# A change to a kernel

A Trainium2 kernel in raw Bass. Each change is traced through the code before it is run; then its result is given, and at the end why.

## The inputs

From the reference program:

~~~python
kernel_name = 'mk_xattn_ffn_d2_seqx_r8_b9f777'
~~~

The reference program's inputs, by name, type and shape:

~~~text
x: float32 [4, 256, 128]
ctx_1024: float32 [4, 256, 128]
L0_xattn_w_cq: float32 [128]
L0_xattn_b_cq: float32 []
L0_xattn_w_c: float32 [128]
L0_xattn_b_c: float32 []
L0_xattn_w_q: float32 [128]
L0_xattn_b_q: float32 []
L0_xattn_W_l: float32 [128, 512]
L0_xattn_b_l: float32 [128]
L0_ffn_Wg: float32 [128, 8]
L0_ffn_W1: float32 [8, 128, 256]
L0_ffn_W2: float32 [8, 128, 256]
L0_ffn_W3: float32 [8, 256, 128]
L1_xattn_W_q: float32 [128, 128]
L1_xattn_W_k: float32 [128, 128]
L1_xattn_W_v: float32 [128, 128]
L1_xattn_W_o: float32 [128, 128]
L1_xattn_b_o: float32 [128]
L1_ffn_kernel: bfloat16 [128, 128]
L1_ffn_input_scale: float32 [1]
L1_ffn_kernel_scale: float32 [1]
L1_ffn_bias: bfloat16 [128]
~~~

## The kernel

This version passes the check below. Parts that the changes do not touch are left out, as marked.

~~~python
import concourse.bass as bass
from concourse import mybir
from contextlib import ExitStack
P = 128
BATCH, SEQ = 4, 256
TOK = BATCH * SEQ
NT = TOK // P
TPB = SEQ // P
HALF = TOK // 2
TPH = NT // 2
E, HID = 8, 256
HB = HID // P
HALVES = ((0, TPH), (TPH, NT))
CHUNKS = ((0, TPH), (TPH, NT - TPB), (NT - TPB, NT))
UNITS = 2 * E
HEADS, HD = 16, 8
HPG = 4
G = HEADS // HPG
QUAD = 32
SHIFT_ROW = 24
# ... lines 21 to 23 left out
C_AQ, C_AK, C_ONE, C_IOTA, C_ID = 0, 1, 2, 3, 3 + E
C_ZERO = C_IOTA
N_CONST = C_ID + P
S_WCQ, S_WQ, S_WC, S_B, S_SIN, S_SK, N_SMALL = 0, 1, 2, 3, 6, 7, 8
def build(nc, x_d, ctx_d, ctxT_d, small_d, const_d, wl_d, bl_d, wg_d, w12_d, w3_d,
          wq_d, wk_d, wv_d, wo_d, bo_d, fk_d, fb_d, rw_d, out_d):
    fp32, r32 = mybir.dt.float32, mybir.dt.float32r
# ... lines 31 to 36 left out
    with stack:
        def sb(name, shape, dt=fp32):
            return stack.enter_context(nc.sbuf_tensor(name, shape, dt))
        def sem(name):
            return stack.enter_context(nc.semaphore(name))
        def plain(ap):
            return ap.bitcast(fp32)
        const = sb("const", [P, N_CONST])
        small = sb("small", [P, N_SMALL])
        ident = const[:, C_ID:C_ID + P]
# ... lines 47 to 50 left out
        wg = sb("wg", [P, E])
        wgs = sb("wgs", [P, 2, E], r32)
        raw = sb("raw", [P, E * 2 * HID + E * HB * P])
        w12raw = raw[:, 0:E * 2 * HID].rearrange("p (e c) -> p e c", e=E)
        w3raw = raw[:, E * 2 * HID:].rearrange("p (e c) -> p e c", e=E)
# ... lines 56 to 62 stand in the diff
        wo = sb("wo", [P, P])
        bo = sb("bo", [1, P])
        ones = sb("ones", [1, P])
# ... lines 66 to 69 left out
        xT = sb("xT", [P, 2, TOK], r32)
# ... lines 71 to 94 left out
        logit = sb("logit", [P, NT, E])
        top = sb("top", [P, NT, 8])
        topi = sb("topi", [P, NT, 8], u32)
        topf = sb("topf", [P, NT, 2])
        gap = sb("gap", [P, 4, NT])
        route = sb("route", [P, 3, NT, E])
# ... lines 101 to 107 stand in the diff
        tanhs = att_flat[:, 0:TOK].rearrange("p (k t) -> p k t", k=HB)
        gated = att_flat[:, TOK:2 * TOK].rearrange("p (k t) -> p k t", k=HB)
        hid = attT[:, 0:2, :, :].rearrange("p a b c -> p a (b c)")
        hids = sb("hids", [P, 2, 2, HB, HALF], r32)
        vall = sb("vall", [P, NT, P])
        vones = sb("vones", [P, TPB, HEADS, QUAD])
        wx_flat = wx[:, :, :, :].rearrange("p e s c -> p (e s c)")
        km = wx_flat[:, 0:G * HPG * SEQ].rearrange("p (g h k) -> p g h k", g=G, h=HPG)
# ... lines 116 to 142 left out
        pair = [stack.enter_context(nc.psum_tensor(f"banks{i}{i + 1}", [P, 1024], fp32)) for i in (3, 5)]
        bk = [lone[i] if i in lone else pair[(i - 3) // 2][:, 512 * ((i - 3) % 2):512 * ((i - 3) % 2 + 1)]
              for i in range(8)]
        names = """
          ld_x ld_ctx ld_par ld_w ld_att stored setup ident16_s v_zero km_zero w12_hi w12_lo w3_hi w3_lo ctx_hi
          ctx_lo wqk_hi wqk_lo wg_hi wg_lo v_ps v_ev bl_added st1 ag1 ve1 rs1 ln1 st2 ag2 ve2 rs2 ln2 st3 ag3
# ... lines 149 to 160 stand in the diff
            sp.dma_start(xs[:, :, :], x_d).then_inc(S["ld_x"], 16)
            sp.dma_start(ctxT[:, :], ctxT_d).then_inc(S["ld_ctx"], 16)
            sp.dma_start(ctx[:, :, :], ctx_d).then_inc(S["ld_ctx"], 16)
# ... lines 164 to 200 stand in the diff
                else:
                    sp.wait_ge(S["out_s"], c // 2 + 1)
                sp.dma_start(out_d[:, slice(*span), :], res[:, slice(*span), :]).then_inc(S["stored"], 16)
            sp.wait_ge(S["stored"], 16 * len(CHUNKS))
        @block.gpsimd
        def _(pool):
# ... lines 207 to 212 left out
            def inverse_deviation(n, part, span):
                tiles = slice(*span)
                pool.wait_ge(S[f"ag{n}"], span[1])
                pool.tensor_scalar(vpe[:, tiles], mv[:, tiles, 1], EPS, None, ALU.add).then_inc(S[f"ve{n}"], 1)
                pool.wait_ge(S[f"ve{n}"], part + 1)
                pool.tensor_tensor(rstd[:, tiles], vpe[:, tiles], expo[:, tiles], ALU.pow).then_inc(S[f"rs{n}"], 1)
                pool.wait_ge(S[f"rs{n}"], part + 1)
# ... lines 220 to 222 left out
            def w12_lo(*experts):
                for e in experts:
                    pool.wait_ge(S["w12_hi"], e + 1)
                    pool.tensor_tensor(w12[:, e, 1, :], w12raw[:, e, :], plain(w12[:, e, 0, :]), ALU.subtract)\
                        .then_inc(S["w12_lo"], 1)
# ... lines 228 to 232 left out
            for e in range(0, E, 2):
                pool.wait_ge(S["w3_hi"], e // 2 + 1)
                pool.tensor_tensor(w3[:, e:e + 2, 1, :], w3raw[:, e:e + 2, :], plain(w3[:, e:e + 2, 0, :]),
                                   ALU.subtract).then_inc(S["w3_lo"], 1)
            pool.wait_ge(S["ctx_hi"], 1)
            pool.tensor_tensor(ctxTs[:, 1, :], ctxT[:, :], plain(ctxTs[:, 0, :]), ALU.subtract)\
                .then_inc(S["ctx_lo"], 1)
            def hidden_lo(n, p, first):
                for k in range(HB):
                    pool.wait_ge(S["hid_hi"], HB * n + k + 1)
                    if not first:
# ... lines 244 to 270 stand in the diff
                pool.wait_ge(S["v_ev"], 2)
                src = vall[:, TPB * b:TPB * (b + 1), :] if isinstance(b, int) else vall[:, bass.ds(TPB * b, TPB), :]
                pool.tensor_copy(vones[:, :, :, 0:HD], src.rearrange("p t (h d) -> p t h d", h=HEADS))\
                    .then_inc(S["v_s"], 1)
                pool.wait_ge(S["v_s"], b + 1)
            def masked_keys(m, g, first):
                pool.wait_ge(S["ks_s"], m + 1)
                if not first:
                    pool.wait_ge(S["s2_ps"], 2 * (m - 3))
                for j in range(2, HPG):
                    rows = slice(QUAD * j, QUAD * (j + 1))
                    pool.tensor_tensor(km[rows, g, j, :], ks[rows, g % 2, :],
                                       const[rows, C_ZERO:C_ZERO + 1].broadcast_to([QUAD, SEQ]), ALU.add)\
                        .then_inc(S["km_pool"], 1)
                    pool.wait_ge(S["km_pool"], 2 * m + j - 1)
            def pool_batch(b, first, last):
                for g in range(G):
                    if g == 1 and not first:
# ... lines 289 to 299 stand in the diff
                pool_batch(b, False, False)
            pool_batch(BATCH - 1, False, True)
            inverse_deviation(4, 0, CHUNKS[0])
            inverse_deviation(4, 1, CHUNKS[1])
            cols = slice(0, CHUNKS[0][1] * P)
            pool.wait_ge(S["f_s"], 4)
            pool.tensor_tensor(fq[:, cols], fv[:, cols], fe[:, cols], ALU.add).then_inc(S["r_pool"], 1)
            inverse_deviation(4, 2, CHUNKS[2])
            pool.wait_ge(S["r_pool"], 1)
            pool.tensor_tensor(fq[:, cols], fq[:, cols], fe[:, cols], ALU.subtract).then_inc(S["q_pool"], 1)
            cols, tiles, n = slice(CHUNKS[1][0] * P, CHUNKS[1][1] * P), slice(*CHUNKS[1]), CHUNKS[1][1] - CHUNKS[1][0]
            pool.wait_ge(S["y_s"], 2)
            pool.tensor_tensor(yz[:, cols].rearrange("p (t d) -> p t d", t=n),
                               yb[:, cols].rearrange("p (t d) -> p t d", t=n),
                               fb[:, :].unsqueeze(1).broadcast_to([P, n, P]), ALU.add).then_inc(S["yz_pool"], 1)
            pool.wait_ge(S["yz_pool"], 1)
            pool.tensor_tensor(res[:, tiles, :], xs[:, tiles, :], yz[:, cols].rearrange("p (t d) -> p t d", t=n),
                               ALU.add).then_inc(S["out_pool"], 1)
        @block.scalar
        def _(act):
            act.dma_start(const[:, :], const_d).then_inc(S["ld_par"], 16)
# ... lines 321 to 323 left out
            for dst, src in ((wqkraw[:, 0, :], wq_d), (wqkraw[:, 1, :], wk_d), (wv[:, :], wv_d),
                             (wo[:, :], wo_d), (bo[:, :], bo_d), (fk[:, :], fk_d), (fb[:, :], fb_d)):
                act.dma_start(dst, src).then_inc(S["ld_att"], 16)
            act.wait_ge(S["ld_par"], 80)
            act.copy(ident16[:, :], ident).then_inc(S["ident16_s"], 1)
            for h in range(2):
# ... lines 330 to 333 left out
                act.copy(cT[:, cols], bk[h][:, :]).then_inc(S["cT_ev"], 1)
            def w12_hi(*experts):
                act.wait_ge(S["ld_w"], 32)
                for e in experts:
                    act.copy(w12[:, e, 0, :], w12raw[:, e, :]).then_inc(S["w12_hi"], 1)
            def row_exp(b):
                act.wait_ge(S["row_max"], b // 2 + 1)
                c0 = (b % 2) * SEQ
# ... lines 342 to 346 left out
            for t in range(NT):
                act.wait_ge(S["s_max"], t // TPB + 1)
                c0 = (t % TPB) * SEQ
# ... lines 350 to 363 left out
            def query_context(h):
                act.wait_ge(S["c2q_ps"], h + 1)
                act.copy(c2qT[:, h * HALF:(h + 1) * HALF], bk[h][:, :]).then_inc(S["c2q_ev"], 1)
            query_context(0)
            act.wait_ge(S["bcol_ps"], 1)
            act.copy(bcol[:, :], bk[7][:, 16:16 + NT]).then_inc(S["bcol_ev"], 1)
# ... lines 370 to 375 left out
            act.copy(q2c[:, :], bk[7][:, 32:32 + BATCH]).then_inc(S["q2c_ev"], 1)
            w12_hi(5, 6, 7)
            for e in range(0, E, 2):
                act.copy(w3[:, e:e + 2, 0, :], w3raw[:, e:e + 2, :]).then_inc(S["w3_hi"], 1)
            for h in range(2):
                act.wait_ge(S["v_ps"], h + 1)
                act.copy(vall[:, h * TPH:(h + 1) * TPH, :], bk[6 + h][:, :]).then_inc(S["v_ev"], 1)
            act.copy(ctxTs[:, 0, :], ctxT[:, :]).then_inc(S["ctx_hi"], 1)
            for h in range(2):
                act.wait_ge(S["xT_ps"], h + 1)
                act.copy(xT[:, 0, h * HALF:(h + 1) * HALF], bk[4 + h][:, :]).then_inc(S["xT_hi"], 1)
            def gates(n, first):
                for k in range(HB):
                    act.wait_ge(S["uv_ps"], HB * n + k + 1)
                    if not first:
                        act.wait_ge(S["gate_s"], HB * (n - 1) + k + 1)
                    act.activation(tanhs[:, k, :], bk[2 * k][:, :], ACT.Tanh, scale=0.5).then_inc(S["tanh_s"], 1)
            def hidden_hi(n, p, early):
                for k in range(HB):
                    act.wait_ge(S["hid_s"], HB * n + k + 1)
                    if not early:
                        act.wait_ge(S["y_ps"], n - 1)
                    act.copy(hids[:, p, 0, k, :], hid[:, k, :]).then_inc(S["hid_hi"], 1)
            gates(0, True)
            for h in range(2):
                act.wait_ge(S["logitT_ps"], h + 1)
                act.copy(logitT[:, h * HALF:(h + 1) * HALF], bk[4 + 3 * h][0:E, :]).then_inc(S["logitT_ev"], 1)
            hidden_hi(0, 0, True)
            act.copy(wqk[:, 0, :, :], wqkraw[:, :, :]).then_inc(S["wqk_hi"], 1)
            act.wait_ge(S["gap_s"], 1)
            act.activation(gap[:, 1, :], gap[:, 0, :], ACT.Exp).then_inc(S["gap_exp"], 1)
            gates(1, False)
            for h in range(2):
# ... lines 409 to 425 stand in the diff
                act.copy(hiQ.bitcast(r32), bk[0][:, 0:SEQ]).then_inc(S["q_hi"], 1)
            def keys_hi(m):
                if not (isinstance(m, int) and m == 0):
                    act.wait_ge(S["ks_s"], m)
                act.activation(hiK.bitcast(r32), bk[0][:, SEQ:2 * SEQ], ACT.Identity,
                               bias=const[:, C_ONE:C_ONE + 1]).then_inc(S["k_hi"], 1)
            def proj_hi(m):
                act.wait_ge(S["proj_ps"], m + 1)
                queries_hi(m)
                keys_hi(m)
            def masked_keys(m, g, first):
                act.wait_ge(S["ks_s"], m + 1)
                if not first:
                    act.wait_ge(S["s2_ps"], 2 * (m - 3))
                for j in range(2):
                    rows = slice(QUAD * j, QUAD * (j + 1))
                    ins = act.copy(km[rows, g, j, :], ks[rows, g % 2, :])
                ins.then_inc(S["km_act"], 1)
# ... lines 444 to 449 left out
            def o_copy(m, g, bank=7):
                act.wait_ge(S["pv_ps"], m + 1)
                act.copy(os_[:, g, :], bk[bank][:, SEQ:2 * SEQ]).then_inc(S["o_ev"], 1)
            def act_batch(b, first, last):
                for g in range(G):
                    m = G * b + g
                    ahead = not (last and g >= 2)
                    if not first or g >= 2:
                        o_copy(m - 2, (g - 2) % G)
# ... lines 459 to 487 stand in the diff
                act_batch(b, False, False)
            act_batch(BATCH - 1, False, True)
            def chunk_norm(c):
# ... lines 491 to 508 left out
            def chunk_turned(c):
# ... lines 510 to 512 left out
                act.copy(xqT[:, cols], bk[c][:, 0:n].bitcast(bf16)).then_inc(S["fT_ev"], 1)
# ... lines 514 to 522 left out
            act.copy(aoT[:, :], bk[7][:, 0:SEQ]).then_inc(S["aoT_ev"], 1)
# ... lines 524 to 534 left out
        def _(dve):
# ... lines 536 to 544 left out
            def scaled(n, part, span, out=xn):
                dve.wait_ge(S[f"ag{n}"], span[1])
                dve.wait_ge(S[f"rs{n}"], part + 1)
                for t in range(*span):
                    dve.tensor_scalar(out[:, t, :], xs[:, t, :], mv[:, t, 0:1], rstd[:, t:t + 1],
                                      ALU.subtract, ALU.mult).then_inc(S[f"ln{n}"], 1)
# ... lines 551 to 637 left out
            def routing():
                dve.wait_ge(S["logit_ps"], 1)
                dve.tensor_copy(logit[:, :, :], bk[7][:, 0:NT * E].rearrange("p (t e) -> p t e", t=NT))\
                    .then_inc(S["logit_ev"], 1)
                dve.wait_ge(S["logit_ev"], 1)
                for t in range(NT):
                    dve.max(top[:, t, :], logit[:, t, :]).then_inc(S["top_s"], 1)
                for t in range(NT):
                    dve.wait_ge(S["top_s"], t + 1)
                    dve.max_index(topi[:, t, :], top[:, t, :], logit[:, t, :]).then_inc(S["topi_s"], 1)
                dve.wait_ge(S["top_s"], NT)
                dve.tensor_tensor(gap[:, 0, :], top[:, :, 1], top[:, :, 0], ALU.subtract).then_inc(S["gap_s"], 1)
                dve.wait_ge(S["topi_s"], NT)
                dve.tensor_copy(topf[:, :, :], topi[:, :, 0:2]).then_inc(S["route_s"], 1)
                dve.wait_ge(S["gap_exp"], 1)
                dve.tensor_scalar(gap[:, 2, :], gap[:, 1, :], 1.0, 2.0, ALU.add, ALU.mult).then_inc(S["route_s"], 1)
                dve.wait_ge(S["route_s"], 2)
                dve.reciprocal(gap[:, 2, :], gap[:, 2, :]).then_inc(S["route_s"], 1)
                dve.wait_ge(S["route_s"], 3)
                dve.tensor_tensor(gap[:, 3, :], gap[:, 1, :], gap[:, 2, :], ALU.mult).then_inc(S["route_s"], 1)
                iota = const[:, C_IOTA:C_IOTA + E].unsqueeze(1).broadcast_to([P, NT, E])
                for r in range(2):
                    dve.wait_ge(S["route_s"], 4)
                    dve.tensor_tensor(route[:, r, :, :], iota, topf[:, :, r:r + 1].broadcast_to([P, NT, E]),
                                      ALU.is_equal).then_inc(S["route_s"], 1)
                for r in range(2):
                    dve.wait_ge(S["route_s"], 5 + r)
                    dve.tensor_tensor(route[:, r, :, :], route[:, r, :, :],
                                      gap[:, 2 + r, :].unsqueeze(2).broadcast_to([P, NT, E]), ALU.mult)\
                        .then_inc(S["route_s"], 1)
                dve.wait_ge(S["route_s"], 8)
                dve.tensor_tensor(rw[:, :, :], route[:, 0, :, :], route[:, 1, :, :], ALU.add).then_inc(S["route_s"], 1)
            def hidden(n, first):
                for k in range(HB):
                    dve.wait_ge(S["tanh_s"], HB * n + k + 1)
                    if not first:
                        dve.wait_ge(S["hid_s"], HB * (n - 1) + k + 1)
                    dve.scalar_tensor_tensor(gated[:, k, :], tanhs[:, k, :], 1.0, bk[2 * k][:, :],
                                             ALU.add, ALU.mult).then_inc(S["gate_s"], 1)
                    dve.wait_ge(S["gate_s"], HB * n + k + 1)
                    if not first:
# ... lines 679 to 703 stand in the diff
                dve.tensor_tensor(xs[:, tiles, :], xs[:, tiles, :],
                                  bk[6 + h][:, :].rearrange("p (t d) -> p t d", t=TPH), ALU.add)\
# ... lines 706 to 715 stand in the diff
                dve.wait_ge(S["k_hi"], m + 1)
                if not first:
                    dve.wait_ge(S["s1_ps"], 4 * (m - 3))
                    dve.wait_ge(S["qa_s"], m - 3)
                dve.scalar_tensor_tensor(qs[:, g, :], hiQ, const[:, C_AQ:C_AQ + 1],
                                         bk[0][:, 0:SEQ], ALU.mult, ALU.add).then_inc(S["qs_s"], 1)
            def stack_keys(m, g, first):
                dve.wait_ge(S["k_hi"], m + 1)
                if not first or g >= 2:
                    dve.wait_ge(S["km_act"], m - 1)
                    dve.wait_ge(S["km_pool"], 2 * (m - 1))
                dve.scalar_tensor_tensor(ks[:, g % 2, :], hiK, const[:, C_AK:C_AK + 1],
                                         bk[0][:, SEQ:2 * SEQ], ALU.mult, ALU.add).then_inc(S["ks_s"], 1)
            def maxima(m, g, pieces, first):
                for r in pieces:
                    dve.wait_ge(S["s1_ps"], 4 * m + r + 1)
                    if not first:
                        dve.wait_ge(S["mT_ps"], m - 1)
                    c0 = SHIFT_ROW + 2 * QUAD * (r % 2)
                    dve.tensor_reduce(negm[:, g % 2, r // 2, c0:c0 + QUAD + 1:QUAD],
                                      bk[1 + r % 2][:, :].rearrange("p (h k) -> p h k", h=2),
                                      AX.X, ALU.max, negate=True).then_inc(S["s1_max"], 1)
            def shifted(m, g, first):
# ... lines 739 to 742 left out
                dve.tensor_tensor(qa[:, g, :], bk[2][:, 0:SEQ], plain(qs[:, g, :]), ALU.add).then_inc(S["qa_s"], 1)
            def normalise(b, t):
# ... lines 745 to 747 left out
                dve.reciprocal(den[:, t, :, :].unsqueeze(3), heads[:, :, :, HD:HD + 1]).then_inc(S["den_s"], 1)
                dve.wait_ge(S["den_s"], 2 * b + t + 1)
                dve.tensor_tensor(ao[:, t, :].rearrange("p (g h d) -> p g h d", g=G, h=HPG),
                                  heads[:, :, :, 0:HD], den[:, t, :, :].unsqueeze(3).broadcast_to([P, G, HPG, HD]),
                                  ALU.mult).then_inc(S["ao_s"], 1)
            def add_attention(b, tiles):
                dve.wait_ge(S["wo_ps"], b + 1)
                dve.tensor_tensor(xs[:, tiles, :], xs[:, tiles, :],
                                  bk[7][:, 0:SEQ].rearrange("p (t d) -> p t d", t=TPB), ALU.add)\
                    .then_inc(S["x3_s"], 1)
            def dve_batch(b, first, last):
                for g in range(G):
                    m = G * b + g
                    more = not (last and g == G - 1)
                    ahead = not (last and g >= 2)
# ... lines 763 to 768 stand in the diff
                    if more:
                        maxima(m + 1, (g + 1) % G, (1, 2), first and g == 0)
                    if g == 1 and not first:
                        normalise(b - 1, 0)
                    if more:
                        maxima(m + 1, (g + 1) % G, (3,), first and g == 0)
                    if g == 1 and not first:
                        normalise(b - 1, 1)
# ... lines 777 to 800 stand in the diff
            dve_batch(BATCH - 1, False, True)
            def chunk_out(c):
                cols = slice(CHUNKS[c][0] * P, CHUNKS[c][1] * P)
                tiles = slice(*CHUNKS[c])
                n = CHUNKS[c][1] - CHUNKS[c][0]
                dve.wait_ge(S["y_s"], c + 1)
                dve.tensor_tensor(yz[:, cols].rearrange("p (t d) -> p t d", t=n),
                                  yb[:, cols].rearrange("p (t d) -> p t d", t=n),
                                  fb[:, :].unsqueeze(1).broadcast_to([P, n, P]), ALU.add).then_inc(S["yz_s"], 1)
                dve.wait_ge(S["yz_s"], c // 2 + 1)
                dve.tensor_tensor(res[:, tiles, :], xs[:, tiles, :], yz[:, cols].rearrange("p (t d) -> p t d", t=n),
                                  ALU.add).then_inc(S["out_s"], 1)
# ... lines 813 to 846 left out
        def _(pe):
            def three(out, w, x, start, stop):
                pe.matmul(out, w[0], x[0], start=start, stop=False)
                pe.matmul(out, w[0], x[1], start=False, stop=False)
                return pe.matmul(out, w[1], x[0], start=False, stop=stop)
            def turn(ln, out, bank, h):
                for t in range(TPH):
                    pe.wait_ge(S[ln], h * TPH + t + 1)
                    ins = pe.transpose(bk[bank][:, t * P:(t + 1) * P], xn[:, h * TPH + t, :], ident)
                ins.then_inc(S[out], 1)
# ... lines 857 to 943 left out
            def logits():
                pe.wait_ge(S["wg_lo"], 1)
                for h in range(2):
                    cols = slice(h * HALF, (h + 1) * HALF)
                    ins = three(bk[4 + 3 * h][0:E, :], (wgs[:, 0, :], wgs[:, 1, :]), (xT[:, 0, cols], xT[:, 1, cols]),
                                True, True)
                    ins.then_inc(S["logitT_ps"], 1)
            def logits_turned():
                pe.wait_ge(S["logitT_ev"], 2)
                for tile in range(NT):
# ... lines 954 to 1011 stand in the diff
                    pe.wait_ge(S["qs_s"], m)
                if late is not None:
                    pe.wait_ge(S["ao_s"], late)
                cols = slice(b * SEQ, (b + 1) * SEQ) if isinstance(b, int) else bass.ds(SEQ * b, SEQ)
                src = (xT, ctxTs)[a]
                ins = three(bk[0][:, a * SEQ:(a + 1) * SEQ],
                            (wqk[:, 0, a, g * P:(g + 1) * P], wqk[:, 1, a, g * P:(g + 1) * P]),
                            (src[:, 0, cols], src[:, 1, cols]), True, True)
                if a == 1 and early:
                    ins.then_inc(S["early_ps"], 1)
                elif a == 1 or early:
                    ins.then_inc(S["proj_ps"], 1)
            def scores(m, g, r, first):
# ... lines 1025 to 1033 left out
                t, pair = r // 2, r % 2
# ... lines 1035 to 1078 left out
                ins.then_inc(S["wo_ps"], 1)
            def pe_batch(b, first, last):
                for g in range(G):
# ... lines 1082 to 1087 stand in the diff
                        scores(m + 1, (g + 1) % G, 1, False)
                        scores(m + 1, (g + 1) % G, 2, False)
                    if g == 1 and not first:
                        pe.wait_ge(S["o_ev"], G * b)
                        pe.wait_ge(S["ks_s"], m + 3)
# ... lines 1093 to 1107 left out
                    if not (last and g >= 1):
                        project(m + 3, (g + 3) % G, b + (g + 3) // G, 0, TPB * b - 1 if g == 1 and not first else None)
                    if not (last and g >= 2):
                        scores(m + 2, (g + 2) % G, 0, False)
                    if not (last and g >= 1):
                        project(m + 3, (g + 3) % G, b + (g + 3) // G, 1)
                    if g == 1 and not first:
                        pe.wait_ge(S["ao_s"], TPB * b)
                    if g == 2 and not first:
# ... lines 1117 to 1146 stand in the diff
                pe_batch(b, False, False)
            pe_batch(BATCH - 1, False, True)
            outputs(G * BATCH - 1, G - 1, BATCH - 1, False, 2)
# ... lines 1150 to 1155 left out
            def chunk_turn(c):
                pe.wait_ge(S["xq_s"], c + 2)
                for t in range(*CHUNKS[c]):
                    c0 = (t - CHUNKS[c][0]) * P // 2
# ... lines 1160 to 1162 left out
            def chunk_product(c):
                pe.wait_ge(S["fT_ev"], c + 1)
                for t in range(*CHUNKS[c]):
                    c0 = (t - CHUNKS[c][0]) * P
# ... lines 1167 to 1173 left out
def kernel(**inputs):
# ... lines 1175 to 1187 left out
    const = np.zeros((P, N_CONST), np.float32)
# ... lines 1189 to 1212 left out
    routing = nc.dram_tensor("routing", (E, TOK), mybir.dt.float32, kind="Internal").ap()
# ... lines 1214 to 1216 left out
~~~

## The check

Each version is built for the chip and then run in the instruction-level simulator with its race detector on. The run must end, and the outputs must be finite and agree with the reference within bounds. A version can fail by a data race, a semaphore race, a deadlock, NaN or inf, wrong values, a read of memory that it has not written, or a refusal by the build. The simulator fills memory that was never written with NaN and refuses most reads of bytes that still belong to an earlier tile. The race detector takes semaphore waits and drains, with what follows from them, as order. Queue order serves between TensorE's matmuls and transposes, except in the row-tile case below; on another engine it does not order a compute instruction's write after an earlier compute instruction's read, whatever the distance. It also counts as data races, when nothing orders them, two engines on one PSUM bank and 32-partition quadrant, reads included; two matmuls from different row tiles of one tiling mode into one bank and quadrant; and two Pool instructions in which different Q7 cores both read or both write the same 16 partitions, the cores being counted from each operand's start partition. A wait on an engine's compute instruction covers its earlier compute instructions. Most reads of SBUF or PSUM bytes last written under another tensor's name are refused, padding included.

## Change 1, to the kernel above

~~~diff
--- before.py
+++ after.py
@@ -56,7 +56,6 @@
         WX = 2 * HID + HB * P
         wx = sb("wx", [P, E, 2, WX], r32)
         w12, w3 = wx[:, :, :, 0:2 * HID], wx[:, :, :, 2 * HID:WX]
-        wxs = sb("wxs", [P, 2, 2, WX], r32)
         wqkraw = sb("wqkraw", [P, 2, G * P])
         wqk = sb("wqk", [P, 2, 2, G * P], r32)
         wv = sb("wv", [P, P])
@@ -101,7 +100,7 @@
         rw = sb("rw", [P, NT, E])
         rwT = sb("rwT", [E, TOK])
         logitT = rwT
-        rwb = sb("rwb", [P, 2, TOK])
+        rwb = sb("rwb", [P, E, HALF])
         accT = cpT
         yw = ccT[:, :].rearrange("p (u t) -> p u t", u=2)
         att_flat = att[:, :, :].rearrange("p t q -> p (t q)")
@@ -149,12 +148,14 @@
           ve3 rs3 ln3 st4 ag4 ve4 rs4 ln4 ln4_act cT_ps cT_ev cpT_ev cw_ps s_ps s_max s_exp s_rinv s_norm aT_ps
           aT_ev c2q_ps c2q_ev cc_ev bsum_s cv_s row_ps row_max row_exp row_inv bcol_ps bcol_ev q2c_ps q2c_ev
           w14_s z_ps z_add xT_ps xT_hi xT_lo logitT_ps logitT_ev logit_ps logit_ev top_s topi_s gap_s gap_exp
-          route_s w12_in0 w12_in1 w3_in0 w3_in1 rwT_ps rwT_ev rw_out rwb0 rwb1 uv_ps tanh_s gate_s hid_s hid_hi
+          route_s rwT_ps rwT_ev rw_out rwb00 rwb01 rwb02 rwb03 rwb10 rwb11 rwb12 rwb13 uv_ps tanh_s gate_s hid_s hid_hi
           hid_lo y_ps y_w y_acc accT_ps moe_s x3T_ps x3T_hi x3T_lo early_ps proj_ps q_hi k_hi qs_s ks_s km_act
           km_pool s1_ps s1_max mT_ps qa_s s2_ps p_s v_s pv_ps o_ev oT_ps den_s ao_s aoT_ps aoT_ev wo_ps x3_s
           rs_s kv_s kovf_s fv_s q_s ovf_s f_s r_s r_pool q_pool nmr_s yz_pool out_pool xq_s fT_ps fT_ev f_ps y_s
           yz_s out_s""".split()
         S = {n: sem(n) for n in names}
+        def added(n):
+            return n - n // E
         block = stack.enter_context(nc.Block())
         @block.sync
         def _(sp):
@@ -164,37 +165,17 @@
             sp.dma_start(wl[:, :, :], wl_d).then_inc(S["ld_par"], 16)
             sp.dma_start(w12raw, w12_d).then_inc(S["ld_w"], 16)
             sp.dma_start(w3raw, w3_d).then_inc(S["ld_w"], 16)
-            def stage(e, parity, what, used):
-                if used:
-                    sp.wait_ge(S[used[0]], used[1])
-                c0, c1 = (0, 2 * HID) if what == "w12" else (2 * HID, WX)
-                src = wx[:, e:e + 1, :, c0:c1] if isinstance(e, int) else wx[:, bass.ds(e, 1), :, c0:c1]
-                sp.dma_start(plain(wxs[:, parity:parity + 1, :, c0:c1]), plain(src))\
-                    .then_inc(S[f"{what}_in{parity}"], 16)
-            def spread(e, parity, reused):
-                if reused:
-                    sp.wait_ge(S["y_w"], 2 * (e - 1))
-                src = rw_d[e:e + 1, :] if isinstance(e, int) else rw_d[bass.ds(e, 1), :]
-                sp.dma_start(rwb[:, parity, :], src.broadcast_to([P, TOK])).then_inc(S[f"rwb{parity}"], 16)
-            sp.wait_ge(S["w12_lo"], 2)
-            for parity in range(2):
-                stage(parity, parity, "w12", None)
-            sp.wait_ge(S["w3_lo"], 1)
-            for parity in range(2):
-                stage(parity, parity, "w3", None)
+            def spread(h, q):
+                src = rw_d[2 * q:2 * q + 2, h * HALF:(h + 1) * HALF].unsqueeze(0).broadcast_to([P, 2, HALF])
+                sp.dma_start(rwb[:, 2 * q:2 * q + 2, :], src).then_inc(S[f"rwb{h}{q}"], 16)
             sp.wait_ge(S["rwT_ev"], 2)
             sp.dma_start(rw_d, rwT[:, :]).then_inc(S["rw_out"], 16)
             sp.wait_ge(S["rw_out"], 16)
-            spread(0, 0, False)
-            spread(1, 1, False)
-            sp.wait_ge(S["w12_lo"], E)
-            sp.wait_ge(S["w3_lo"], E // 2)
-            with sp.Fori(1, E // 2) as i:
-                for parity in range(2):
-                    e = 2 * i + parity
-                    stage(e, parity, "w12", ("uv_ps", 2 * HB * (e - 1)))
-                    spread(e, parity, True)
-                    stage(e, parity, "w3", ("y_ps", 2 * (e - 1)))
+            for q in range(E // 2):
+                spread(0, q)
+            for q in range(E // 2):
+                sp.wait_ge(S["y_w"], 2 * q + 2)
+                spread(1, q)
             for c, span in enumerate(CHUNKS):
                 if c == 1:
                     sp.wait_ge(S["out_pool"], 1)
@@ -244,27 +225,25 @@
                         pool.wait_ge(S["y_ps"], n - 1)
                     pool.tensor_tensor(hids[:, p, 1, k, :], hid[:, k, :], plain(hids[:, p, 0, k, :]),
                                        ALU.subtract).then_inc(S["hid_lo"], 1)
-            def accumulate(n, p, first):
+            def accumulate(n):
                 pool.wait_ge(S["y_w"], n + 1)
-                cols = slice(p * HALF, (p + 1) * HALF)
-                if first:
-                    pool.tensor_copy(accT[:, cols], yw[:, p, :]).then_inc(S["y_acc"], 1)
-                else:
-                    pool.wait_ge(S["y_acc"], n - 1)
-                    pool.tensor_tensor(accT[:, cols], accT[:, cols], yw[:, p, :], ALU.add)\
-                        .then_inc(S["y_acc"], 1)
+                h = n // E
+                if n % E > 1:
+                    pool.wait_ge(S["y_acc"], added(n) - 1)
+                cols = slice(h * HALF, (h + 1) * HALF)
+                pool.tensor_tensor(accT[:, cols], accT[:, cols], yw[:, n % 2, :], ALU.add).then_inc(S["y_acc"], 1)
             hidden_lo(0, 0, True)
             pool.wait_ge(S["wqk_hi"], 1)
             pool.tensor_tensor(wqk[:, 1, :, :], wqkraw[:, :, :], plain(wqk[:, 0, :, :]), ALU.subtract)\
                 .then_inc(S["wqk_lo"], 1)
-            for n in range(1, 4):
-                hidden_lo(n, n % 2, n < 2)
-            for n in range(2):
-                accumulate(n, n, True)
-            with pool.Fori(1, UNITS // 4) as i:
-                for j in range(4):
-                    hidden_lo(4 * i + j, j % 2, False)
-                    accumulate(4 * i + j - 2, j % 2, False)
+            hidden_lo(1, 1, True)
+            for n in range(2, UNITS):
+                hidden_lo(n, n % 2, False)
+                if (n - 2) % E:
+                    accumulate(n - 2)
+                if n == UNITS - 3:
+                    inverse_deviation(3, 0, HALVES[0])
+            accumulate(UNITS - 2)
             def values(b, first):
                 if not first:
                     pool.wait_ge(S["pv_ps"], G * b)
@@ -289,11 +268,10 @@
                         values(b, False)
                     if not (last and g >= 2):
                         masked_keys(G * b + g + 2, (g + 2) % G, first and g < 2)
-            inverse_deviation(3, 0, HALVES[0])
-            pool.wait_ge(S["km_zero"], 1)
-            for m in range(2):
-                masked_keys(m, m, True)
+            pool.wait_ge(S["km_zero"], G)
+            masked_keys(0, 0, True)
             inverse_deviation(3, 1, HALVES[1])
+            masked_keys(1, 1, True)
             values(0, True)
             pool_batch(0, True, False)
             with pool.Fori(1, BATCH - 1) as b:
@@ -409,17 +387,17 @@
                 act.wait_ge(S["rwT_ps"], h + 1)
                 act.copy(rwT[:, h * HALF:(h + 1) * HALF], bk[4 + h][0:E, :]).then_inc(S["rwT_ev"], 1)
             hidden_hi(1, 1, True)
-            gates(2, False)
-            hidden_hi(2, 0, False)
-            gates(3, False)
-            hidden_hi(3, 1, False)
-            with act.Fori(1, UNITS // 4) as i:
-                for j in range(4):
-                    gates(4 * i + j, False)
-                    hidden_hi(4 * i + j, j % 2, False)
+            for n in range(2, UNITS):
+                gates(n, False)
+                hidden_hi(n, n % 2, False)
+                if n >= UNITS - G:
+                    g = n - (UNITS - G)
+                    act.wait_ge(S["y_ps"], UNITS - G - 1)
+                    act.copy(wx_flat[:, g * HPG * SEQ:(g + 1) * HPG * SEQ],
+                             const[:, C_ZERO:C_ZERO + 1].broadcast_to([P, HPG * SEQ])).then_inc(S["km_zero"], 1)
             def norm_hi(h):
                 act.wait_ge(S["x3T_ps"], h + 1)
-                act.copy(xT[:, 0, h * HALF:(h + 1) * HALF], bk[3 + h][:, :]).then_inc(S["x3T_hi"], 1)
+                act.copy(xT[:, 0, h * HALF:(h + 1) * HALF], bk[6 + h][:, :]).then_inc(S["x3T_hi"], 1)
             def queries_hi(m):
                 if not (isinstance(m, int) and m == 0):
                     act.wait_ge(S["qs_s"], m)
@@ -459,29 +437,23 @@
                     if ahead:
                         masked_keys(m + 2, (g + 2) % G, first and g < 2)
                     exps(m, g, 0, first and g < 2)
+                    if g == 1 and first:
+                        norm_hi(1)
                     if g == 2 and not first:
                         act.wait_ge(S["aoT_ps"], b)
                         act.copy(aoT[:, :], bk[7][:, 0:SEQ]).then_inc(S["aoT_ev"], 1)
                     if not (last and g >= 1):
                         proj_hi(m + 3)
                     exps(m, g, 1, first and g < 2)
-            for parity in range(2):
-                act.wait_ge(S[f"w12_in{parity}"], 16 * E // 2)
-                act.wait_ge(S[f"w3_in{parity}"], 16 * E // 2)
-            act.copy(wx_flat[:, 0:G * HPG * SEQ], const[:, C_ZERO:C_ZERO + 1].broadcast_to([P, G * HPG * SEQ]))\
-                .then_inc(S["km_zero"], 1)
-            act.wait_ge(S["km_zero"], 1)
+            norm_hi(0)
             act.wait_ge(S["early_ps"], 1)
             keys_hi(0)
+            act.wait_ge(S["proj_ps"], 1)
+            queries_hi(0)
+            act.wait_ge(S["km_zero"], G)
             masked_keys(0, 0, True)
-            act.wait_ge(S["early_ps"], 2)
-            keys_hi(1)
-            norm_hi(0)
+            proj_hi(1)
             masked_keys(1, 1, True)
-            for m in range(2):
-                act.wait_ge(S["proj_ps"], m + 1)
-                queries_hi(m)
-            norm_hi(1)
             proj_hi(2)
             act_batch(0, True, False)
             with act.Fori(1, BATCH - 1) as b:
@@ -679,25 +651,17 @@
                         dve.wait_ge(S["hid_lo"], HB * (n - 1) + k + 1)
                     dve.tensor_tensor(hid[:, k, :], gated[:, k, :], bk[2 * k + 1][:, :], ALU.mult)\
                         .then_inc(S["hid_s"], 1)
-            def weigh(n, parity, pair, h, first):
+            def weigh(n):
+                h, e = n // E, n % E
                 dve.wait_ge(S["y_ps"], n + 1)
-                cols = slice(h * HALF, (h + 1) * HALF)
-                dve.wait_ge(S[f"rwb{parity}"], 16 * pair + 16)
-                if not first:
-                    dve.wait_ge(S["y_acc"], n - 1)
-                dve.tensor_tensor(yw[:, h, :], bk[4 + h][:, :], rwb[:, parity, cols], ALU.mult)\
-                    .then_inc(S["y_w"], 1)
-            hidden(0, True)
-            routing()
-            hidden(1, False)
-            hidden(2, False)
-            hidden(3, False)
-            for n in range(2):
-                weigh(n, 0, 0, n, True)
-            with dve.Fori(1, UNITS // 4) as i:
-                for j in range(4):
-                    hidden(4 * i + j, False)
-                    weigh(4 * i + j - 2, 1 - j // 2, i - 1 + j // 2, j % 2, False)
+                dve.wait_ge(S[f"rwb{h}{e // 2}"], 16)
+                if e == 0:
+                    out = accT[:, h * HALF:(h + 1) * HALF]
+                else:
+                    out = yw[:, n % 2, :]
+                    if n > 2:
+                        dve.wait_ge(S["y_acc"], added(n - 2))
+                dve.tensor_tensor(out, bk[4 + n % 2][:, :], rwb[:, e, :], ALU.mult).then_inc(S["y_w"], 1)
             def add_experts(h):
                 tiles = slice(h * TPH, (h + 1) * TPH)
                 dve.wait_ge(S["accT_ps"], h + 1)
@@ -706,10 +670,22 @@
                     .then_inc(S["moe_s"], 1)
             def sum_moments(h):
                 moments(3, HALVES[h], lambda t: dve.wait_ge(S["moe_s"], h + 1))
+            hidden(0, True)
+            routing()
+            hidden(1, False)
+            for n in range(2, UNITS):
+                hidden(n, False)
+                weigh(n - 2)
+                if n == UNITS - 4:
+                    add_experts(0)
+                if n == UNITS - 3:
+                    sum_moments(0)
+                if n == UNITS - 2:
+                    scaled(3, 0, HALVES[0])
             def norm_lo(h):
                 cols = slice(h * HALF, (h + 1) * HALF)
                 dve.wait_ge(S["x3T_hi"], h + 1)
-                dve.tensor_tensor(xT[:, 1, cols], bk[3 + h][:, :], plain(xT[:, 0, cols]), ALU.subtract)\
+                dve.tensor_tensor(xT[:, 1, cols], bk[6 + h][:, :], plain(xT[:, 0, cols]), ALU.subtract)\
                     .then_inc(S["x3T_lo"], 1)
             def stack_queries(m, g, first):
                 dve.wait_ge(S["q_hi"], m + 1)
@@ -763,6 +739,10 @@
                     if more:
                         maxima(m + 1, (g + 1) % G, (0,), first and g == 0)
                     shifted(m, g, first)
+                    if g == 0 and first:
+                        scaled(3, 1, HALVES[1])
+                    if g == 2 and first:
+                        norm_lo(1)
                     if ahead:
                         stack_queries(m + 2, (g + 2) % G, first and g < 2)
                         stack_keys(m + 2, (g + 2) % G, first and g < 2)
@@ -777,24 +757,19 @@
                     if g == 3 and not first:
                         tiles = bass.ds(TPB * (b - 1), TPB) if not last else slice(TPB * (b - 1), TPB * b)
                         add_attention(b - 1, tiles)
-            weigh(UNITS - 2, 1, E // 2 - 1, 0, False)
-            add_experts(0)
-            sum_moments(0)
-            weigh(UNITS - 1, 1, E // 2 - 1, 1, False)
+            norm_lo(0)
+            weigh(UNITS - 2)
+            stack_keys(0, 0, True)
+            weigh(UNITS - 1)
+            stack_queries(0, 0, True)
             dve.wait_ge(S["setup"], 1)
-            dve.wait_ge(S["km_zero"], 1)
-            stack_keys(0, 0, True)
-            scaled(3, 0, HALVES[0])
+            maxima(0, 0, range(1), True)
             add_experts(1)
+            maxima(0, 0, range(1, 2), True)
+            stack_queries(1, 1, True)
             stack_keys(1, 1, True)
-            norm_lo(0)
             sum_moments(1)
-            stack_queries(0, 0, True)
-            maxima(0, 0, range(2), True)
-            scaled(3, 1, HALVES[1])
-            stack_queries(1, 1, True)
             maxima(0, 0, range(2, 4), True)
-            norm_lo(1)
             dve_batch(0, True, False)
             with dve.Fori(1, BATCH - 1) as b:
                 dve_batch(b, False, False)
@@ -954,58 +929,62 @@
                     ins = pe.transpose(bk[7][:, tile * E:(tile + 1) * E], logitT[:, tile * P:(tile + 1) * P],
                                        ident[0:E, 0:E])
                 ins.then_inc(S["logit_ps"], 1)
-            def up(n, pair, parity, h, first, blocks=range(HB)):
-                if h == 0:
-                    pe.wait_ge(S[f"w12_in{parity}"], 16 * pair + 16)
+            def up(n, blocks=range(HB)):
+                h, e = n // E, n % E
+                pe.wait_ge(S["w12_lo"], e + 1)
                 cols = slice(h * HALF, (h + 1) * HALF)
                 x = (xT[:, 0, cols], xT[:, 1, cols])
                 for k in blocks:
                     for w, used in enumerate(("gate_s", "hid_s")):
-                        if not first:
+                        if n > 0:
                             pe.wait_ge(S[used], HB * (n - 1) + k + 1)
                         c0 = w * HID + k * P
-                        ins = three(bk[2 * k + w][:, :], (wxs[:, parity, 0, c0:c0 + P], wxs[:, parity, 1, c0:c0 + P]),
+                        ins = three(bk[2 * k + w][:, :], (w12[:, e, 0, c0:c0 + P], w12[:, e, 1, c0:c0 + P]),
                                     x, True, True)
                     ins.then_inc(S["uv_ps"], 1)
-            def down(n, pair, parity, h, first):
-                pe.wait_ge(S[f"w3_in{parity}"], 16 * pair + 16)
+            def down(n):
+                e, p = n % E, n % 2
+                pe.wait_ge(S["w3_lo"], e // 2 + 1)
                 pe.wait_ge(S["hid_lo"], HB * (n + 1))
-                if not first:
+                if n > 1:
                     pe.wait_ge(S["y_w"], n - 1)
                 for k in range(HB):
-                    c0 = 2 * HID + k * P
-                    ins = three(bk[4 + h][:, :], (wxs[:, parity, 0, c0:c0 + P], wxs[:, parity, 1, c0:c0 + P]),
-                                (hids[:, h, 0, k, :], hids[:, h, 1, k, :]), k == 0, k == HB - 1)
+                    ins = three(bk[4 + p][:, :], (w3[:, e, 0, k * P:(k + 1) * P], w3[:, e, 1, k * P:(k + 1) * P]),
+                                (hids[:, p, 0, k, :], hids[:, p, 1, k, :]), k == 0, k == HB - 1)
                 ins.then_inc(S["y_ps"], 1)
+            def first_half_turned():
+                pe.wait_ge(S["y_acc"], added(E - 1))
+                for t in range(TPH):
+                    ins = pe.transpose(bk[6][:, t * P:(t + 1) * P], accT[:, t * P:(t + 1) * P], ident)
+                ins.then_inc(S["accT_ps"], 1)
+            def second_half_turned():
+                pe.wait_ge(S["y_acc"], added(UNITS - 2))
+                pe.wait_ge(S["y_w"], UNITS)
+                for t in range(TPH):
+                    out = bk[7][:, t * P:(t + 1) * P]
+                    pe.matmul(out, accT[:, HALF + t * P:HALF + (t + 1) * P], ident, start=True, stop=False)
+                    ins = pe.matmul(out, yw[:, 1, t * P:(t + 1) * P], ident, start=False, stop=True)
+                ins.then_inc(S["accT_ps"], 1)
             pe.wait_ge(S["xT_lo"], 1)
-            up(0, 0, 0, 0, True)
+            up(0)
             pe.wait_ge(S["xT_lo"], 2)
             pe.wait_ge(S["v_ev"], 2)
             logits()
-            up(1, 0, 0, 1, False, (0,))
+            up(1, (0,))
             logits_turned()
-            up(1, 0, 0, 1, False, (1,))
+            up(1, (1,))
             pe.wait_ge(S["route_s"], 9)
             for h in range(2):
                 for t in range(TPH):
                     ins = pe.transpose(bk[4 + h][0:E, t * P:(t + 1) * P], rw[:, h * TPH + t, :], ident)
                 ins.then_inc(S["rwT_ps"], 1)
-            for n in range(2, 4):
-                up(n, 0, 1, n % 2, False)
-                pe.wait_ge(S["rwT_ev"], 2)
-                down(n - 2, 0, 0, n % 2, True)
-            with pe.Fori(1, UNITS // 4) as i:
-                for j in range(4):
-                    up(4 * i + j, i, j // 2, j % 2, False)
-                    down(4 * i + j - 2, i - 1 + j // 2, 1 - j // 2, j % 2, False)
-            def sum_turned(h):
-                pe.wait_ge(S["y_acc"], UNITS - 3 + h)
-                pe.wait_ge(S["y_w"], UNITS - 1 + h)
-                for t in range(TPH):
-                    out = bk[6 + h][:, t * P:(t + 1) * P]
-                    pe.matmul(out, accT[:, h * HALF + t * P:h * HALF + (t + 1) * P], ident, start=True, stop=False)
-                    ins = pe.matmul(out, yw[:, h, t * P:(t + 1) * P], ident, start=False, stop=True)
-                ins.then_inc(S["accT_ps"], 1)
+            for n in range(2, UNITS):
+                up(n)
+                if n == 2:
+                    pe.wait_ge(S["rwT_ev"], 2)
+                down(n - 2)
+                if n == UNITS - 5:
+                    first_half_turned()
             def project(m, g, b, a, late=None, early=False):
                 if a == 0 and not early:
                     pe.wait_ge(S["ks_s"], m)
@@ -1082,6 +1061,10 @@
                     m = G * b + g
                     more = not (last and g == G - 1)
                     turn_maxima(m, g)
+                    if first and g == 1:
+                        turn("ln3", "x3T_ps", 7, 1)
+                    if first and g == 2:
+                        pe.wait_ge(S["x3T_lo"], 2)
                     if not first or g >= 2:
                         outputs(m - 2, (g - 2) % G, b if g >= 2 else b - 1, first and g == 2)
                     if more:
@@ -1117,30 +1100,26 @@
                         pe.wait_ge(S["aoT_ev"], b)
                     if g == 3 and not first:
                         pe.wait_ge(S["x3_s"], b)
-            down(UNITS - 2, E // 2 - 1, 1, 0, False)
-            pe.wait_ge(S["gate_s"], HB * UNITS - 1)
+            turn("ln3", "x3T_ps", 6, 0)
+            down(UNITS - 2)
             pe.wait_ge(S["ctx_lo"], 1)
             pe.wait_ge(S["wqk_lo"], 1)
+            pe.wait_ge(S["gate_s"], HB * UNITS - 1)
             project(0, 0, 0, 1, early=True)
-            sum_turned(0)
-            down(UNITS - 1, E // 2 - 1, 1, 1, False)
-            sum_turned(1)
+            down(UNITS - 1)
+            pe.wait_ge(S["x3T_lo"], 1)
             pe.wait_ge(S["ks_s"], 1)
-            project(1, 1, 0, 1, early=True)
-            turn("ln3", "x3T_ps", 3, 0)
-            pe.wait_ge(S["x3T_lo"], 1)
-            pe.wait_ge(S["ks_s"], 2)
             project(0, 0, 0, 0, early=True)
+            second_half_turned()
             for r in range(2):
                 scores(0, 0, r, True)
-            project(1, 1, 0, 0, early=True)
+            for a in range(2):
+                project(1, 1, 0, a)
             for r in range(2, 4):
                 scores(0, 0, r, True)
-            turn("ln3", "x3T_ps", 4, 1)
             for a in range(2):
                 project(2, 2, 0, a)
             scores(1, 1, 0, False)
-            pe.wait_ge(S["x3T_lo"], 2)
             pe.wait_ge(S["setup"], 1)
             pe_batch(0, True, False)
             with pe.Fori(1, BATCH - 1) as b:
~~~

### Trace

1. Hunks in order.
- `wxs` goes; `rwb` becomes [P, E, HALF].
- Semaphores `w12_in*`, `w3_in*` go; eight `rwb{h}{q}` arrive; `added(n) = n - n // E`.
- SP: staging removed; `spread(h, q)` loads expert pairs per half.
- Pool: units reordered (h = n // 8, e = n % 8); `accumulate`; `inverse_deviation(3, 0)` moves into the loop; `km_zero` wait becomes 4.
- ACT: loop unrolled; `km` zeroed in four pieces over `wx_flat`; `norm_hi` reads `bk[6 + h]`; `norm_hi(1)` moves into batch 0; prologue reordered.
- DVE: `weigh(n)`; `norm_lo` on `bk[6 + h]`; `scaled(3, 1)` and `norm_lo(1)` move into batch 0.
- PE: `up` and `down` read `w12`, `w3` directly; two turned functions on `bk[6]`, `bk[7]`; `turn("ln3")` into banks 6 and 7; prologue reordered.

2. Space. `wxs` freed 2·2·768·4 = 12288 bytes. `rwb` grows from 8192 to 16384 bytes. The net is 4096 bytes less. The semaphore count rises by two.

3. `rwb`. `spread(1, q)` waits `y_w` ≥ 2q + 2, which is `weigh(2q)` and `weigh(2q + 1)`, the readers of those slices. `weigh(8 + e)` waits `rwb1{e // 2}` ≥ 16. Each semaphore has one DMA. The source repeats by broadcast, and the destination names each element once.

4. `y_acc`. `accumulate` runs for 1..7 and 9..14. The counts after each are 1..7, then added(9) = 8 up to added(14) = 13.
- `accumulate(2)` waits ≥ 1; `accumulate(10)` waits ≥ 8, its predecessor.
- `weigh(3)` waits added(1) = 1, the last reader of `yw[:, 1]`. `weigh(9)` waits 7. `weigh(10)` waits added(8) = 7, which covers `accumulate(6)`. `weigh(15)` waits added(13) = 12.
- `weigh(2)` and `weigh(8)` overwrite nothing that is still being read.
- `second_half_turned` waits 13 and `y_w` ≥ 16.

All counts are reachable.

5. Zeroing `km` over `wx`. One expert holds 2·768 = 1536 elements, so the 4096 zeroed elements cover experts 0, 1 and part of 2. Their last readers are `up(8..10)` and `down(8..10)`. The wait is `y_ps` ≥ 16 − 4 − 1 = 11, which is `down(10)`, and a wait on it covers earlier PE instructions. `down(10)` is issued in trip n = 12 after `up(12)` and needs `hid_lo` of unit 10, so ACT's wait after `hidden_hi(12)` is met. Pool's and ACT's writes of `wx` precede through `w12_lo` and `w3_lo`. ACT and Pool wait `km_zero` ≥ 4. The output dtype of the copy is the one the old copy had.

6. Bank 6. `first_half_turned` (n = 11) waits `y_acc` ≥ 7. `accumulate(7)` needs `weigh(7)` at DVE trip 9 and `hidden_lo(9)`, both reachable. `add_experts(0)` reads bank 6 at DVE trip 12. `turn("ln3", …, 6, 0)` waits `ln3`, which follows `rs3`, `ag3` and `moe_s` ≥ 1, so the read is covered.

Deadlock check: Pool after trip 13 waits `ag3` ≥ 4 from `sum_moments(0)` at DVE trip 13. That needs `hid_lo` of unit 12 and `down(11)`, both earlier. `scaled(3, 0)` at trip 14 then finds `rs3` = 1.

7. Is `xT` half 0 free for `norm_hi(0)`? It waits `x3T_ps` ≥ 1, a PE instruction after every `up`, so the reads are covered. `norm_lo(0)` waits `x3T_hi` ≥ 1, which also separates ACT and DVE on bank 6. The writers of bank 6 inside the batches are left out.

8. Bank 0 prologue.
- `project(0, a=1, early)` waits `gate_s` ≥ 31, the last DVE read of bank 0; ACT's tanh precedes it. It raises `early_ps` to 1.
- `keys_hi(0)` gives `k_hi` = 1, and `stack_keys(0)` gives `ks_s` = 1.
- `project(0, a=0, early)` waits `ks_s` ≥ 1 and raises `proj_ps` to 1.
- `queries_hi(0)` reads bank 0 and gives `q_hi` = 1.
- `stack_queries(0)` waits `q_hi` ≥ 1 and `k_hi` ≥ 1, then reads bank 0.

Does `project(1, a=0)` wait for that read? It has `ks_s` ≥ 1 and, in the same branch by indentation, `pe.wait_ge(S["qs_s"], m)`, so `qs_s` ≥ 1. `proj_ps` then counts 2 for m = 1 and 3 for m = 2, matching `proj_hi`.

`keys_hi(1)` reads bank 0 while DVE may run `stack_queries(1)`, but that waits `k_hi` ≥ 2. `hiK` and `hiQ` reuse waits `ks_s` ≥ 1 and `qs_s` ≥ 1.

9. Banks 1 and 2. `scores(0, 0, 0)` writes `bk[1]` and r = 1 writes `bk[2]`; `hidden(15)` is their last reader. `down(15)` precedes them and waits `hid_lo` ≥ 32, which follows `hid_s` ≥ 32. That orders the overwrite.

10. Bank 7, first uses. `second_half_turned` writes after the `routing` read, ordered through `route_s`. Each tile's `start=True` comes after the previous tile's group has closed, and only the bits are cleared. `add_experts(1)` waits `accT_ps` ≥ 2. `turn("ln3", …, 7, 1)` waits `ln3` 5..8, following `moe_s` ≥ 2.

11. Is there a cycle around that turn? DVE runs `scaled(3, 1)` after `shifted(0)` at g = 0. It needs `rs3` = 2. Pool reaches `inverse_deviation(3, 1)` after `masked_keys(0)`, needing only `ks_s` ≥ 1 and `ag3` = 8 from the prologue. PE meets the turn at g = 1 after `turn_maxima(1)`, which needs `maxima(1)` from DVE's g = 0.

ACT's `norm_hi(1)` follows `exps(1, 1, 0)`, which depends on PE's g = 1 work after the turn. `x3T_ps` = 2 is then already raised.

PE at g = 2 waits `x3T_lo` ≥ 2 after `turn_maxima(2)`. DVE gives it after `maxima(3, …, (0,))` and `shifted(2)`. The first needs `s1_ps` ≥ 13, from `scores(m + 2, …, 0)` at PE's g = 1. The second needs `turn_maxima(2)`, issued before the wait. `qs` for m = 2 comes from `proj_hi(2)` in the prologue. `norm_hi(1)` does not depend on PE's g = 2. No printed wait closes a cycle; the bodies of `exps`, `shifted` and `turn_maxima` are left out.

12. Bank 7, later uses. `o_copy` reads `bk[7][:, SEQ:2 * SEQ]`, first at g = 2 after `pv_ps` ≥ 1. `outputs(0)` at g = 2 follows the `x3T_lo` ≥ 2 wait, so both readers of the turned data are done. Batch 0 at g < 2 has no `outputs`.

`xT` half 1 is first read for b = 2, long after that wait. `norm_hi(1)` overwrites it after `x3T_ps` ≥ 2, past `up(15)`. `xn` tiles 4..7 are disjoint from those of the first turn.

13. Removed waits. `dve.wait_ge(S["km_zero"], 1)` is gone; no printed DVE line touches `km`, and PE reaches `km` in `scores`, whose waits are left out. In the old order DVE's wait also put the attention stacks after the staging DMAs, which no longer exist. Whether `qs`, `ks`, `hiQ` or `hiK` alias expert buffers is in omitted lines. `stack_keys(0)` follows `down(14)` as before. `keys_hi(0)` follows `early_ps` as before.

`up` and `down` wait `w12_lo` ≥ e + 1 and `w3_lo` ≥ e // 2 + 1, matching the Pool counts; the high parts precede through `w12_hi` and `w3_hi`.

14. Weighing. No printed line shows a fault. The riskiest new accesses are the zeroing over live expert weights, closed by `act.wait_ge(S["y_ps"], UNITS - G - 1)`, and the reuse of bank 7 in batch 0, closed by `pe.wait_ge(S["x3T_lo"], 2)`. The remaining risk is a race or cycle through omitted bodies and aliases. The forecast is a pass.

Verdict before the run: it passes the check (chance of passing: 66 in 100).

### Result

The version failed with a data race.

~~~text
RaceCondition: Serialization hazard (Pool instruction with Q7 core 4 reading SBUF partitions 64-79 then Pool instruction with Q7 core 0 reading SBUF partitions 64-79): the earlier instruction is Pool instruction #79 and engine Pool is only synchronized with Pool instructions through #78 when the current instruction issues; two Q7 cores both reading, or both writing, the same 16 SBUF partitions at the same time can corrupt data and hang the Pool engine (seen on trn2 hardware). Make the Pool engine wait for the earlier instruction's completion before it issues the current one.
Earlier instruction:
I-270 :  PL TensorTensor wait:S[y_acc]>=12 out=[dt.float32@cpT_set+512:[[1024, 128], [1, 512]]] in=[dt.float32@cpT_set+512:[[1024, 128], [1, 512]], dt.float32@ccT_set:[[1024, 128], [1, 512]]] op=AluOpType.add  update:S[y_acc]++1
Current instruction:
I-273 :  PL TensorTensor wait:S[ks_s]>=1 out=[dt.float32r@wx_set+786944:[[12288, 32], [1, 256]]] in=[dt.float32@raw_set+397312:[[6144, 32], [1, 256]], dt.float32@const_set+8899:[[139, 32], [0, 256]]] op=AluOpType.add  update:S[km_pool]++1
~~~

## Trying a fix

The message names two Pool instructions. I-270, Pool #79, is the add of `accumulate(UNITS - 2)`: it waits `y_acc` >= added(14) - 1 = 12, starts at partition 0 and spans 128, so core 4 serves partitions 64-79. I-273 waits `ks_s` >= 1 and raises `km_pool`: it is `masked_keys(0, 0, True)` at j = 2, whose rows start at 64, so core 0 serves 64-79. Pool is synchronized only through #78. The waits on `km_zero` and `ks_s` do not cover #79. The change set this off by moving `inverse_deviation(3, 0, HALVES[0])`, which ends in a wait on its own `rs3`, from between Pool's last `accumulate` and `masked_keys(0, 0, True)` into the loop. The repair needs a Pool wait for `y_acc` = added(14) = 13 after that add; once there, it covers all earlier Pool work. Other printed crossings, around `inverse_deviation(3, 1)`, `masked_keys(1, 1)` and `values(0)`, already wait on `km_pool`, `rs3` or `v_s`.

~~~diff
--- before.py
+++ after.py
@@ -245,4 +245,5 @@
                     inverse_deviation(3, 0, HALVES[0])
             accumulate(UNITS - 2)
+            pool.wait_ge(S["y_acc"], added(UNITS - 2))
             def values(b, first):
                 if not first:
~~~

The add of unit 14 raises `y_acc` to its final 13, so the new wait is reachable, depends on nothing later and adds no cycle. It orders that add, and every earlier Pool instruction, before the 32-partition adds. Those wait on `km_pool` one by one, and `inverse_deviation` waits on its own results. What remains is a second fault hidden behind this one, likely in the reordered prologue or in the left-out bodies that use banks 6 and 7. Chance of passing: 80 in 100.

The patched version passed the check.

The pass confirms that the race was the missing Pool wait after `accumulate(UNITS - 2)`, and the hidden second fault that the forecast feared did not show in this run; the patched version was not run on a chip. The patch cures the fault: Pool waits for its own last add. It gives up the overlap of that add with Pool's first `masked_keys`, and no part of the change. No other printed place needs mending.

## Why change 1 failed

The deciding rule comes from the message and from the check's description: cores are counted from each operand's start partition, and two Pool instructions in which different cores both read, or both write, the same 16 partitions need a wait that covers the earlier one, or an explicit drain, between them, whatever tensors they touch.

Before the change, the Pool waits on `ve3` and `rs3` inside `inverse_deviation(3, 0, HALVES[0])` covered all earlier Pool work at this spot.

The message reports corruption and hangs on trn2. The Trainium skill, "GPSIMD Engine Reference", agrees that consecutive Pool instructions are no barrier between cores. These two instructions share no bytes. A chip run: not run.

The trace in hindsight. Step 1 noted "`inverse_deviation(3, 0)` moves into the loop", but step 13, "Removed waits", did not list the `ve3` and `rs3` waits that moved with it.

Step 11 visited the spot for deadlock only: "needing only `ks_s` ≥ 1 and `ag3` = 8". Its "only" is false: Pool also waits `km_zero` ≥ 4 there. Step 4 followed `y_acc` = 13 to `second_half_turned` alone, which PE issues after `pe.wait_ge(S["ks_s"], 1)` and so cannot order `masked_keys(0)`.

The unchecked assumption was that Pool neighbours on different tensors need no order. The printed code and the check showed otherwise:
- `rows = slice(QUAD * j, QUAD * (j + 1))` with j from 2 starts at partition 64.
- The check states the Q7 rule.
- `masked_keys` waits `km_pool` after each of its own instructions.

Step 14's "No printed line shows a fault" is therefore false. So is its "The remaining risk is a race or cycle through omitted bodies and aliases", because both Pool instructions and the waits between them are printed. The space and semaphore counts of step 2 and the counts of steps 4 and 5 recount correctly. The trace named no second fault, and the run of the patched version reported none.

To carry over. When a Pool block that waits on Pool's own semaphore is moved, list the Pool instructions that no wait separates any more. Where operands that start at different partitions make different cores both read, or both write, the same 16 partitions, find a wait that covers the earlier one's completion, even if they share no tensor.
